# A change to a kernel

A Trainium2 kernel in raw Bass. Each change is traced through the code before it is run; then its result is given, and at the end why.

## The inputs

From the reference program:

~~~python
kernel_name = 'mk_conv_attn_hybrid_d2_conv_nchw384_r2_b8c695'
~~~

The reference program's inputs, by name, type and shape:

~~~text
x: float32 [8, 192, 32, 32]
L0_conv_q_w: float32 [192, 192]
L0_conv_q_gamma: float32 [192]
L0_conv_q_beta: float32 [192]
L0_conv_q_mean: float32 [192]
L0_conv_q_var: float32 [192]
L0_conv_k_w: float32 [192, 192]
L0_conv_k_gamma: float32 [192]
L0_conv_k_beta: float32 [192]
L0_conv_k_mean: float32 [192]
L0_conv_k_var: float32 [192]
L0_conv_v_w: float32 [192, 192]
L0_conv_v_gamma: float32 [192]
L0_conv_v_beta: float32 [192]
L0_conv_v_mean: float32 [192]
L0_conv_v_var: float32 [192]
L0_conv_p_w: float32 [192, 192]
L0_conv_p_gamma: float32 [192]
L0_conv_p_beta: float32 [192]
L0_conv_p_mean: float32 [192]
L0_conv_p_var: float32 [192]
L1_attn_Wq: float32 [192, 192]
L1_attn_Wk: float32 [192, 192]
L1_attn_Wv: float32 [192, 192]
L1_attn_Wo: float32 [192, 192]
L1_attn_bo: float32 [192]
L1_ffn_gate_w: float32 [192, 4]
L1_ffn_gate_b: float32 [4]
L1_ffn_w1: float32 [4, 192, 768]
L1_ffn_b1: float32 [4, 768]
L1_ffn_w2: float32 [4, 768, 192]
L1_ffn_b2: float32 [4, 192]
~~~

## The kernel

This version passes the check below. Parts that the changes do not touch are left out, as marked.

~~~python
# ... lines 1 to 4 stand in the diff
F32 = mybir.dt.float32
F16 = mybir.dt.float16
BF16 = mybir.dt.bfloat16
ALU = mybir.AluOpType
ACT = mybir.ActivationFunctionType
AX = mybir.AxisListType
B, C, N = 8, 192, 1024
P = 128
CC = C // 2
NT = N // P
QB = 512
NB = N // QB
TB = QB // P
TAIL = C - P
GROUPS = 32
SPIKE_HEADS = 8
HEADS, D = 6, C // 6
PAIRS = HEADS // 2
EXPERTS, HID = 4, 4 * C
HC = HID // P
CHUNKS = EXPERTS * HC
QK_PARTS = 3
# ... lines 27 to 37 left out
MAGIC = 1.5 * 2.0 ** 23
# ... lines 39 to 41 left out
K_ID, K_MKQ, K_MQK, K_GRP, K_BLK = 0, P, 2 * P, 3 * P, 3 * P + CC
K_ROW, K_TIE = 3 * P + 2 * CC, 3 * P + 2 * CC + 1
K_COLS = K_TIE + EXPERTS * EXPERTS
FRONT_STEPS, TAIL_STEPS = 53, 33
M_ITEMS = [(b, t, half, pair) for b in range(NB) for t in range(b * TB, (b + 1) * TB)
           for half in range(b + 1) for pair in range(PAIRS)]
E_ITEMS = [(b, pair, kc) for b in range(NB) for pair in range(PAIRS) for kc in range((b + 1) * TB)]
NM, NE = len(M_ITEMS), len(E_ITEMS)
# ... lines 50 to 54 left out
TAIL_AT = ({"wo": 18.5, "residual": 18.5, "norm": 22.5, "turn": 25.5, "high": 26.5, "low": 26.5, "scores": 29.5,
# ... lines 56 to 74 stand in the diff
        self.due = next(part, None)
    def until(self, step):
        while self.due is not None and self.due <= step:
            self.due = next(self.part, None)
    def finish(self):
        while self.due is not None:
            self.due = next(self.part, None)
class Count:
    def __init__(self):
        self.n = 0
    def more(self, n):
        self.n += n
        return self.n
def run_ends():
    return [j for j, (b, pair, kc) in enumerate(E_ITEMS) if kc == (b + 1) * TB - 1]
def build(nc, x_ch, x_tok, consts, w_conv, bn, w_in, w_out, b1, b2, gate_b, out):
    with ExitStack() as ctx:
# ... lines 92 to 98 left out
        def at(s, img, n):
            return img * per_image[s.name] + n
# ... lines 101 to 108 left out
        group = kst[0:CC, K_GRP:K_GRP + CC]
# ... lines 110 to 125 left out
        tmp = sb("tmp", [P, NT * 2 * C], F32)
        xs = sb("xs", [CC + 1, 2, N], F16)
        ai = xs
        kv32 = sb("kv32", [CC, 2, CC], F32)
# ... lines 130 to 139 left out
        qk = qk_all[:, :].rearrange("p (half j n) -> p half j n", half=2, j=QK_PARTS)
# ... lines 141 to 147 left out
        kvi = as16[:, 0:NT * 2 * C].rearrange("p (t c) -> p t c", t=NT)
        qi = as16[0:CC, 2 * NT * C:2 * NT * C + 2 * N].rearrange("p (c n) -> p c n", c=2)
# ... lines 150 to 163 left out
        gn_s = sb("gn_s", [CC, 2], F32)
        gn_d = sb("gn_d", [CC, 2, 4], F32)
        gn_v = sb("gn_v", [CC, 2], F32)
        gn_m = sb("gn_m", [CC, 2], F32)
        gn_b = sb("gn_b", [CC, 2], F32)
        g_st = [sb("g_var", [CC, 2], F32), sb("g_pow", [CC, 2], F32), sb("g_tmp", [CC, 2], F32)]
# ... lines 170 to 201 left out
        ps = ctx.enter_context(nc.psum_tensor("ps", [P, 8, QB], F32))
# ... lines 203 to 212 left out
        bn_ps = sem("bn_ps")
# ... lines 214 to 217 left out
        front_step = sem("front_step", FRONT_STEPS)
        gn_rhs = sem("gn_rhs", 2)
        gn_ps = sem("gn_ps", 2)
        var_ready = sem("var_ready", 2)
# ... lines 222 to 224 left out
        xs_ready = sem("xs_ready", 2)
        q_ps = sem("q_ps", 2 * NB)
        q_relu = sem("q_relu", 2 * NB)
        kv_ps = sem("kv_ps", NT)
        kv_relu = sem("kv_relu", NT)
        q_int = sem("q_int", NB)
        kv_int = sem("kv_int", NT // 2)
# ... lines 232 to 234 left out
        a_int = sem("a_int", NB)
# ... lines 236 to 243 left out
        qk_lo = sem("qk_lo", QK_PARTS * NB)
# ... lines 245 to 255 left out
        e_done = sem("e_done", NE)
        pv_done = sem("pv_done", NE)
        rden_ready = sem("rden_ready", NORM_STEPS * NB * PAIRS)
        o_done = sem("o_done", NB * PAIRS)
# ... lines 260 to 268 left out
        gate_used = sem("gate_used", NB)
# ... lines 270 to 276 left out
        y_used = sem("y_used", NB * EXPERTS)
# ... lines 278 to 288 left out
# ... lines 289 to 297 stand in the diff
                for b in range(NB):
                    tok = slice(b * QB, (b + 1) * QB)
                    sp.wait_ge(qk_hi, at(qk_hi, img, QK_PARTS * (b + 1)))
                    sp.wait_ge(qk_lo, at(qk_lo, img, QK_PARTS * (b + 1)))
# ... lines 302 to 323 left out
            def load_later(i):
                sp.wait_ge(stage_lo, 4 if i == 0 else len(pieces) + i)
# ... lines 326 to 336 stand in the diff
            def project(dst, high, low, cols, tok, tokens_stationary):
                for n, (w, a, c) in enumerate(((win_h, high, 0), (win_l, high, 0), (win_h, low, 0),
# ... lines 339 to 357 left out
            def scores(img, j):
# ... lines 359 to 366 left out
                for a in range(2):
# ... lines 368 to 373 left out
                    if diagonal:
                        for keys in HALVES:
# ... lines 376 to 427 stand in the diff
                                           qi[:, m, b * QB:(b + 1) * QB], start=(n == 0), stop=(n == 1))
# ... lines 429 to 435 stand in the diff
                        mm = pe.matmul(ps[:, 4 + t // 2, (t % 2) * C:(t % 2 + 1) * C],
                                       ai[0:rows, c, t * P:(t + 1) * P], w[0:rows, c, 3 * C:4 * C],
                                       start=(n == 0), stop=(n == 3))
# ... lines 439 to 450 stand in the diff
                    project(ps[:, 4 + i % 4, :], ah, al, slice(COL_QK + j * P, COL_QK + (j + 1) * P),
# ... lines 452 to 458 stand in the diff
                                 slice(COL_V, COL_V + C), slice(t * P, (t + 1) * P), True)
# ... lines 460 to 466 stand in the diff
                    if i == NM // 3:
# ... lines 468 to 493 left out
            def tail(img, b, later):
                when, bank = TAIL_AT[b], 2 + 2 * b
# ... lines 496 to 501 stand in the diff
                    tok = slice(t * P, (t + 1) * P)
                    pe.matmul(dst, o32[:, 0, tok], wo32[:, 0, :], start=True, stop=False)
# ... lines 504 to 516 left out
            def attend(img, later):
                def weigh(j):
                    b, pair, kc = E_ITEMS[j]
                    run = b * PAIRS + pair
                    bank = PV_BANK[run]
                    q0 = max(0, kc - b * TB) * P
                    last = kc == (b + 1) * TB - 1
                    if kc == 0:
                        if run >= 2:
                            pe.wait_ge(o_done, at(o_done, img, run - 1))
                        elif later:
                            pe.wait_ge(h_act, at(h_act, img, 0))
                    pe.wait_ge(e_done, at(e_done, img, j + 1))
                    for a in range(2):
                        mm = pe.matmul(ps[a * 2 * D:(a + 1) * 2 * D, bank, q0:QB],
                                       v32[:, kc * PAIRS + pair, a * D:(a + 2) * D],
# ... lines 533 to 538 stand in the diff
                    if j == 3:
                        if later:
                            pe.wait_ge(y_used, at(y_used, img, 0))
# ... lines 542 to 547 stand in the diff
                def hidden(i):
                    b, n = divmod(i, CHUNKS)
                    if i == 0:
                        pe.wait_ge(o_done, at(o_done, img, NB * PAIRS - 1))
# ... lines 552 to 584 left out
                for i in range(NB * CHUNKS + F_LAG):
# ... lines 586 to 593 left out
# ... lines 594 to 602 stand in the diff
                    for c in range(2):
                        mm = pe.transpose(ps[0:CC + 1, p, n * C + c * CC:n * C + (c + 1) * CC],
# ... lines 605 to 613 stand in the diff
            attend(0, False)
            pe.wait_ge(stage_lo, n_pieces)
            for img in range(B - 1):
                experts(img, Aside(front(img + 1, True)))
                attend(img + 1, True)
# ... lines 619 to 667 stand in the diff
                    act.wait_ge(v_ps, at(v_ps, img, t // 2 + 1))
                    act.activation(v32_heads[:, t * PAIRS:(t + 2) * PAIRS, 0:3:2, :],
# ... lines 670 to 676 stand in the diff
# ... lines 677 to 688 left out
            def high_of_piece(i):
                kind, c0, w = later_pieces[i]
                act.wait_ge(stage_in[1], 16 * (len(pieces) // 2 + i + 1))
                act.activation(wout_h_flat[:, c0:c0 + w], stage[:, 1, 0:w], ACT.Copy, scale=W_SCALE)\
# ... lines 693 to 698 stand in the diff
                    bank = 4 + 2 * (j % 2)
                    scale = float(1 / (A_SCALE * A_SCALE * np.sqrt(D)))
                    if j == 3 and previous is not None:
                        act.wait_ge(h_lo, at(h_lo, img, 0))
                    if j >= N_P32:
                        act.wait_ge(pv_done, at(pv_done, img, j - N_P32 + 1))
                    act.activation(p32[j % N_P32][:, :, q0:QB], ps[:, bank:bank + 2, q0:QB],
                                   ACT.Exp, scale=scale).then_inc(e_done, 1)
                    if j == 4 and previous is not None:
                        store(previous, 1)
                    if previous is None and j in LATER_AT:
# ... lines 710 to 715 stand in the diff
                aside = Aside(tail(img, 1))
                for i in range(NB * CHUNKS):
                    n = i % CHUNKS
                    act.wait_ge(h_ps, at(h_ps, img, i + 1))
                    if i == 0:
                        act.wait_ge(pv_done, at(pv_done, img, NE))
                    if i >= N_H:
                        act.wait_ge(h_lo, at(h_lo, img, i - N_H + 1))
                    act.activation(h32[:, i % N_H, :], ps[:, H_BANK[i], :], ACT.Gelu,
                                   scale=1 / (U_SCALE * W_SCALE), bias=b1_sb[:, n:n + 1])\
                       .then_inc(h_act, 1)
                    if i >= N_H:
                        act.wait_ge(f2_done, at(f2_done, img, i - N_H + 1))
                    elif i == 0 and img == 0:
                        act.wait_ge(stage_lo, n_pieces)
                    act.wait_ge(h_act, at(h_act, img, i + 1))
                    act.activation(h_h[:, i % N_H, :], h32[:, i % N_H, :], ACT.Copy, scale=A_SCALE)\
                       .then_inc(h_hi, 1)
                    aside.until(i)
                    following.until(i)
                    if i == CHUNKS + 4:
                        store(img, 0)
                following.finish()
# ... lines 739 to 741 left out
            for dst, src in ((b1_sb[:, :], b1), (b2_st[:, :], b2), (gb_sb[:, :, :], gate_b),
                             (wo32[:, :, :], w_out[:, CHUNKS * C:].rearrange("p (k c) -> p k c", k=2))):
# ... lines 744 to 750 stand in the diff
                dst = {"head": win_h, "tail": win_t, "out": wout_h_flat}[kind][:, c0:c0 + w]
                act.activation(dst, src, ACT.Copy, scale=W_SCALE).then_inc(stage_hi, 1)
# ... lines 753 to 764 left out
        def _(pool):
# ... lines 766 to 774 left out
            def group_power(img):
                pool.wait_ge(var_ready, at(var_ready, img, 1))
                nc.gpsimd.tensor_tensor(g_st[1][:, :], g_st[0][:, :], minus_half[0:CC, 0:2], ALU.pow)\
                  .then_inc(pow_done, 1)
# ... lines 779 to 792 left out
            def attend(img):
                pool.wait_ge(var_ready, at(var_ready, img, 2))
                nc.gpsimd.tensor_tensor(norm1.pow[:, :], norm1.var[:, :], minus_half[:, 0:NT], ALU.pow)\
                  .then_inc(pow_done, 1)
                spread_keys(img)
                def power_of_tail(b):
# ... lines 799 to 804 stand in the diff
# ... lines 805 to 808 left out
# ... lines 809 to 815 stand in the diff
        @block.vector
        def _(dve):
# ... lines 818 to 842 left out
            def normalized_block(norm, img, src, b, tiles, step, steps, signal):
                for n, t in zip(tiles, range(b * TB, (b + 1) * TB)):
                    V.tensor_scalar(u[:, t, 0:C], src[:, t, :], norm.mean[:, n:n + 1],
                                    norm.rstd[:, n:n + 1], ALU.subtract, ALU.mult).then_inc(step, 1)
# ... lines 847 to 855 stand in the diff
                        V.bn_stats(gn_st[:, c, s, :], xc[:, c, s * 512:(s + 1) * 512]).then_inc(front_step, 1)
# ... lines 857 to 865 stand in the diff
                dve.wait_ge(front_step, at(front_step, img, steps.more(1)))
                V.tensor_tensor(gn_d[:, :, :], gn_d[:, :, :], gn_d[:, :, :], ALU.mult).then_inc(front_step, 1)
                dve.wait_ge(front_step, at(front_step, img, steps.more(1)))
                V.scalar_tensor_tensor(out=gn_d[:, :, :], in0=part[:, :, :, 2], scalar=4 / N,
# ... lines 870 to 908 stand in the diff
                dve.wait_ge(front_step, at(front_step, img, steps.more(1)))
# ... lines 910 to 916 stand in the diff
                    dve.wait_ge(front_step, at(front_step, img, steps.more(1)))
                    V.tensor_scalar(ai[0:CC, :, b * QB:(b + 1) * QB], tx[:, :, b * QB:(b + 1) * QB],
# ... lines 919 to 925 stand in the diff
                    ins = V.scalar_tensor_tensor(
                        out=t1[:, 2 * i:2 * i + 2, :],
                        in0=ps[:, 4 + i, 0:2 * C].rearrange("p (t c) -> p t c", t=2), scalar=1 / SPIKE_SCALE,
# ... lines 929 to 947 stand in the diff
                                           in1=ah[:, :, b * QB:(b + 1) * QB], op0=ALU.mult,
# ... lines 949 to 962 stand in the diff
# ... lines 963 to 980 left out
            def tail(img, b, later):
# ... lines 982 to 1055 left out
                V.scalar_tensor_tensor(out=gate[:, tiles, :], in0=gpr[:, :, :],
                                       scalar=1 / (A_SCALE * W_SCALE),
                                       in1=gt2[:, :, None].broadcast_to(each),
# ... lines 1059 to 1065 stand in the diff
                    bank = PV_BANK[run]
# ... lines 1067 to 1078 left out
                    else:
# ... lines 1080 to 1082 left out
                        for a in range(2):
                            row, h = 3 * a * D, (2 * pair + a) % 4
                            ins = V.tensor_tensor(o32[h * D:(h + 1) * D, pair // 2, :],
# ... lines 1086 to 1091 stand in the diff
                    if run < len(ends) and j >= ends[run] + 3:
# ... lines 1093 to 1095 left out
                    if not later and j - 2 in LATER_AT:
                        i = LATER_AT.index(j - 2)
                        kind, c0, w = later_pieces[i]
                        dve.wait_ge(stage_hi, len(pieces) + i + 1)
# ... lines 1100 to 1105 stand in the diff
                    for part in range(NORM_PARTS):
                        normalize(run, part)
            def experts(img, following):
                def add_expert(y):
                    b, e = divmod(y, EXPERTS)
                    dve.wait_ge(f2_done, at(f2_done, img, (y + 1) * HC))
                    for t in range(TB):
                        n = b * TB + t
                        if y and t == 0:
                            dve.wait_ge(y_used, at(y_used, img, y))
                        ins = V.scalar_tensor_tensor(
                            out=acc[:, n, :], in0=ps[:, 2 + t // 2, (t % 2) * C:(t % 2 + 1) * C],
                            scalar=gate[:, n, e:e + 1], in1=acc[:, n, :], op0=ALU.mult, op1=ALU.add)
                    ins.then_inc(y_used, 1)
                aside = Aside(tail(img, 1, True))
                for i in range(NB * CHUNKS + F_LAG):
                    following.until(i - 0.5)
                    if i >= F_LAG and (i - F_LAG) % HC == HC - 1:
                        add_expert((i - F_LAG) // HC)
                    if i < NB * CHUNKS:
                        if i >= N_H:
                            dve.wait_ge(f2_done, at(f2_done, img, i - N_H + 1))
                        s = i % N_H
                        dve.wait_ge(h_hi, at(h_hi, img, i + 1))
                        V.scalar_tensor_tensor(out=h_l[:, s, :], in0=h32[:, s, :], scalar=A_SCALE,
                                               in1=h_h[:, s, :], op0=ALU.mult, op1=ALU.subtract)\
                         .then_inc(h_lo, 1)
                    aside.until(i)
                    following.until(i)
                following.finish()
            setup = Count()
            def step(ins):
                ins.then_inc(setup_dve, 1)
                dve.wait_ge(setup_dve, setup.more(1))
            def newton(y, v, a, into):
# ... lines 1141 to 1150 stand in the diff
            step(V.tensor_tensor(bn_t[:, 2, :], bn_t[:, 1, :], bn_st[:, :, 0], ALU.mult))
            step(V.tensor_tensor(bn_t[:, 0, :], bn_t[:, 2, :], bn_st[:, :, 2], ALU.mult))
            V.tensor_tensor(bn_t[:, 3, :], bn_st[:, :, 1], bn_t[:, 0, :], ALU.subtract).then_inc(bn_ready, 1)
# ... lines 1154 to 1164 stand in the diff
                step(V.scalar_tensor_tensor(out=three, in0=three, scalar=W_SCALE, in1=ps[0:CC, 0:3, 0:C],
# ... lines 1166 to 1168 left out
                                 ps[CC:CC + 1, 0:3, C:2 * C], SPIKE_SCALE, None, ALU.mult))
# ... lines 1170 to 1176 stand in the diff
            step(V.tensor_scalar(mask_qk[:, :], kst[:, K_MQK:K_MQK + P], MASKED, None, ALU.mult))
            for n, (kind, c0, w) in enumerate(pieces):
                dve.wait_ge(stage_hi, n + 1)
                rows = slice(TAIL, P) if kind == "tail" else slice(0, P)
                hi = {"head": win_h, "tail": win_t, "out": wout_h_flat}[kind][rows, c0:c0 + w]
                lo = {"head": win_l, "tail": win_t, "out": wout_l_flat}[kind][rows, c0:c0 + w]
# ... lines 1183 to 1199 stand in the diff
# ... lines 1200 to 1253 left out
~~~

## The check

Each version is built for the chip and then run in the instruction-level simulator with its race detector on. The run must end, and the outputs must be finite and agree with the reference within bounds. A version can fail by a data race, a semaphore race, a deadlock, NaN or inf, wrong values, a read of memory that it has not written, or a refusal by the build. The simulator fills memory that was never written with NaN and refuses most reads of bytes that still belong to an earlier tile.

## Change 1, to the kernel above

~~~diff
--- before.py
+++ after.py
@@ -1,4 +1,5 @@
 from contextlib import ExitStack
+from itertools import chain
 import numpy as np
 import concourse.bass as bass
 from concourse import mybir
@@ -56,19 +57,30 @@
             "gate": 29.5, "best": 31.5},
            {"wo": 4, "residual": 4, "norm": 6, "turn": 9, "high": 9, "low": 9, "scores": 10,
             "gate": 10, "best": 13})
-FRONT_AT = {"stats": 3, "sums": 4.5, "sums2": 5.5, "variance": 5.5, "clip": 6, "xs": 8.5,
-            "q": 10.5, "q_int": 11.5, "kv": 12.5, "kv_int": 13, "kvm": 16.5, "kvm_split": 17.5,
+FIRST_AT = {"stats": 3, "sums": 4.5, "sums2": 5.5, "variance": 5.5, "clip": 6, "relu": 7.5, "xs": 8.5,
+            "q": 10.5, "q1": 12.5, "q_int": 11.5, "kv": 12.5, "kv_int": 13, "kvm": 16.5, "kvm_split": 17.5,
             "attn": 18.5, "attn_int": 18.5, "p": 19.5, "residual": 19.5, "norm": 22, "turn": 24,
             "high": 25, "low": 25, "qk": 26, "qk_lo": 26, "v": 30, "maxima": 34.5}
+EARLY_AT = {"stats": 0, "sums": 3, "sums2": 4.5, "variance": 4.5, "clip": 7, "relu": 8, "xs": 9.5}
+FRONT_AT = {"q": 4, "q1": 6, "q_int": 5, "kv": 7, "kv_int": 7.5, "kvm": 11, "kvm_split": 12,
+            "attn": 13, "attn_int": 13, "p": 14, "residual": 14, "norm": 16.5, "turn": 18.5,
+            "high": 19.5, "low": 19.5, "qk": 20.5, "qk_lo": 20.5, "v": 24.5, "maxima": 28.5}
 PIECE_AT = (10, 12, 14, 16, 18)
 LATER_AT = (6, 18)
-PER_CHUNK = 2.75
+PER_CHUNK = 2
 NORM_PARTS = 3
 NORM_STEPS = 4
+KVM_BANK = 6
 PV_BANK = (0, 1, 0, 1, 0, 1)
 H_BANK = (0, 6) + tuple(i % 2 for i in range(2, NB * CHUNKS))
-def maximum_step(i):
-    return FRONT_AT["maxima"] + int(2 * i / PER_CHUNK) / 2
+def maximum_step(when, i):
+    return when["maxima"] + int(2 * i / PER_CHUNK) / 2
+def group_bank(img):
+    return 2 if img else 7
+def query_bank(later, b, m):
+    return 6 + m if later else 6 - 2 * b + m
+def key_value_bank(later, t):
+    return 6 + t % 2 if later else 4 + (t + 2) % 4
 class Aside:
     def __init__(self, part):
         self.part = part
@@ -289,9 +301,10 @@
         block = ctx.enter_context(nc.Block())
         @block.sync
         def _(sp):
-            def load(img):
+            def load_channels(img):
                 sp.wait_ge(xs_ready, at(xs_ready, img, 0))
                 sp.dma_start(xc[:, :, :], x_ch[img]).then_inc(x_ch_in, 16)
+            def load_tokens(img):
                 sp.wait_ge(t1_ready, at(t1_ready, img, 0))
                 sp.dma_start(xt[:, :, :], x_tok[img]).then_inc(x_tok_in, 16)
             def spread(img):
@@ -326,11 +339,14 @@
                 kind, c0, w = later_pieces[i]
                 sp.dma_start(stage[:, 1, 0:w], w_out[:, c0:c0 + w]).then_inc(stage_in[1], 16)
             load_later(0)
+            load_channels(1)
             for img in range(B - 1):
                 spread(img)
                 if img == 0:
                     load_later(1)
-                load(img + 1)
+                load_tokens(img + 1)
+                if img + 2 < B:
+                    load_channels(img + 2)
             spread(B - 1)
         @block.tensor
         def _(pe):
@@ -376,52 +392,61 @@
                             mm = pe.matmul(ps[keys, bank, q0:q0 + P], identb[:, keys],
                                            mask_kq[:, :], start=False, stop=True)
                 mm.then_inc(e_ps, 1)
+            def early(img, when):
+                yield when["sums"]
+                pe.wait_ge(gn_rhs, at(gn_rhs, img, 1))
+                if img > 1:
+                    pe.wait_ge(y_used, at(y_used, img - 1, 0))
+                pe.matmul(ps[0:CC, group_bank(img), 0:2], group, gn_s[:, :], start=True, stop=True)\
+                  .then_inc(gn_ps, 1)
+                yield when["sums2"]
+                pe.wait_ge(gn_rhs, at(gn_rhs, img, 2))
+                pe.matmul(ps[0:CC, group_bank(img), 2:4], group, gn_v[:, :], start=True, stop=True)\
+                  .then_inc(gn_ps, 1)
             def front(img, later):
-                yield FRONT_AT["sums"]
-                pe.wait_ge(gn_rhs, at(gn_rhs, img, 1))
-                if later:
-                    pe.wait_ge(e_done, at(e_done, img, 0))
-                pe.matmul(ps[0:CC, 7, 0:2], group, gn_s[:, :], start=True, stop=True)\
-                  .then_inc(gn_ps, 1)
-                yield FRONT_AT["sums2"]
-                pe.wait_ge(gn_rhs, at(gn_rhs, img, 2))
-                pe.matmul(ps[0:CC, 7, 2:4], group, gn_v[:, :], start=True, stop=True)\
-                  .then_inc(gn_ps, 1)
+                when = FRONT_AT if later else FIRST_AT
                 for b in range(NB):
-                    yield FRONT_AT["q"] + 2 * b
+                    yield when["q1" if b else "q"]
                     if b == 0:
                         pe.wait_ge(xs_ready, at(xs_ready, img, 2))
+                        if later:
+                            pe.wait_ge(e_done, at(e_done, img, 0))
                     elif later:
-                        pe.wait_ge(gate_used, at(gate_used, img, 0))
+                        pe.wait_ge(q_relu, at(q_relu, img, 2))
                     for m in range(2):
                         for n, (w, c) in enumerate(((wc_h, 0), (wc_l, 0), (wc_h, 1), (wc_l, 1))):
-                            mm = pe.matmul(ps[0:CC, 6 - 2 * b + m, :], w[0:CC, c, m * CC:(m + 1) * CC],
+                            mm = pe.matmul(ps[0:CC, query_bank(later, b, m), :], w[0:CC, c, m * CC:(m + 1) * CC],
                                            xs[0:CC, c, b * QB:(b + 1) * QB], start=(n == 0), stop=(n == 3))
                         mm.then_inc(q_ps, 1)
                 for t in range(NT):
                     if t % 2 == 0:
-                        yield FRONT_AT["kv"] + t // 2
-                    if t < 4:
+                        yield when["kv"] + t // 2
+                    if later:
+                        pe.wait_ge(*((q_relu, at(q_relu, img, t + 3)) if t < 2 else
+                                     (kv_relu, at(kv_relu, img, t - 1))))
+                    elif t < 4:
                         pe.wait_ge(q_relu, at(q_relu, img, t + 1))
                     else:
                         pe.wait_ge(kv_relu, at(kv_relu, img, t - 3))
                     for n, (w, c) in enumerate(((wc_h, 0), (wc_l, 0), (wc_h, 1), (wc_l, 1))):
                         rows = CC + 1 if c == 0 else CC
-                        mm = pe.matmul(ps[:, 4 + (t + 2) % 4, 0:2 * C], xs[0:rows, c, t * P:(t + 1) * P],
+                        mm = pe.matmul(ps[:, key_value_bank(later, t), 0:2 * C], xs[0:rows, c, t * P:(t + 1) * P],
                                        w[0:rows, c, C:3 * C], start=(n == 0), stop=(n == 3))
                     mm.then_inc(kv_ps, 1)
-                yield FRONT_AT["kvm"] + 0.5
+                yield when["kvm"] + 0.5
                 pe.wait_ge(kv_int, at(kv_int, img, NT // 2))
                 for m in range(2):
                     for t in range(NT):
-                        mm = pe.matmul(ps[0:CC, 4, m * CC:(m + 1) * CC], kvi[:, t, m * CC:(m + 1) * CC],
+                        mm = pe.matmul(ps[0:CC, KVM_BANK, m * CC:(m + 1) * CC], kvi[:, t, m * CC:(m + 1) * CC],
                                        kvi[:, t, C + m * CC:C + (m + 1) * CC],
                                        start=(t == 0), stop=(t == NT - 1))
                 mm.then_inc(kvm_ps, 1)
                 for b in range(NB):
-                    yield FRONT_AT["attn"] + b
+                    yield when["attn"] + b
                     pe.wait_ge(kv_split, at(kv_split, img, 1))
                     pe.wait_ge(q_int, at(q_int, img, b + 1))
+                    if b == 0 and later:
+                        pe.wait_ge(gate_used, at(gate_used, img, 0))
                     for m in range(2):
                         for n, w in enumerate((kv_h, kv_l)):
                             mm = pe.matmul(ps[0:CC, 4 + 2 * b + m, :], w[:, m, :],
@@ -429,7 +454,7 @@
                     mm.then_inc(at_ps, 1)
                 for t in range(NT):
                     if t % TB == 0:
-                        yield FRONT_AT["p"] + t // TB
+                        yield when["p"] + t // TB
                         pe.wait_ge(a_int, at(a_int, img, t // TB + 1))
                     for n, (w, c) in enumerate(((wc_h, 0), (wc_l, 0), (wc_h, 1), (wc_l, 1))):
                         rows = CC + 1 if c == 0 else CC
@@ -439,12 +464,12 @@
                     if t % 2:
                         mm.then_inc(p_ps, 1)
                 for b in range(NB):
-                    yield FRONT_AT["turn"] + b + 0.5
+                    yield when["turn"] + b + 0.5
                     pe.wait_ge(a_ready, at(a_ready, img, b + 1))
                     transpose_block(b, 4 + 2 * b).then_inc(a_tr, 1)
                 for i in range(QK_PARTS * NB):
                     b, j = divmod(i, QK_PARTS)
-                    yield FRONT_AT["qk"] + i // 2 + (0.5 if i % 2 else 0)
+                    yield when["qk"] + i // 2 + (0.5 if i % 2 else 0)
                     pe.wait_ge(al_done, at(al_done, img, 1 if i < 2 else 2))
                     if i >= 4:
                         pe.wait_ge(qk_lo, at(qk_lo, img, i - 3))
@@ -452,7 +477,7 @@
                             slice(b * QB, (b + 1) * QB), False).then_inc(qk_ps, 1)
                 for t in range(NT):
                     if t % 4 == 0:
-                        yield FRONT_AT["v"] + t // 4
+                        yield when["v"] + t // 4
                     if t % 2 == 0:
                         pe.wait_ge(qk_lo, at(qk_lo, img, min(5 + t // 2, QK_PARTS * NB)))
                     mm = project(ps[:, 4 + t // 2, (t % 2) * C:(t % 2 + 1) * C], ah, al,
@@ -460,7 +485,7 @@
                     if t % 2:
                         mm.then_inc(v_ps, 1)
                 for i, (b, t, half, pair) in enumerate(M_ITEMS):
-                    yield maximum_step(i)
+                    yield maximum_step(when, i)
                     if i == 0:
                         pe.wait_ge(heads_in[0], at(heads_in[0], img, whole(heads_in[0])))
                         pe.wait_ge(keys_in[0], at(keys_in[0], img, whole(keys_in[0])))
@@ -496,6 +521,8 @@
                 yield when["wo"]
                 if b:
                     pe.wait_ge(e_done, at(e_done, img, NE))
+                elif img + 1 < B:
+                    pe.wait_ge(var_ready, at(var_ready, img + 1, 1))
                 pe.wait_ge(o_done, at(o_done, img, (b + 1) * PAIRS))
                 for t in range(TB):
                     dst = ps[:, bank + t // 2, (t % 2) * C:(t % 2 + 1) * C]
@@ -533,6 +560,7 @@
                                        p32[j % N_P32][:, a, q0:QB], start=(kc == 0), stop=last)
                     mm.then_inc(pv_done, 1)
                 aside = Aside(tail(img, 0, later))
+                following = Aside(early(img + 1, EARLY_AT) if img + 1 < B else iter(()))
                 for j in range(NE + PV_LAG):
                     if 2 <= j < NE:
                         scores(img, j)
@@ -542,6 +570,7 @@
                         maximum_rows(img, 1, 3)
                     if j >= PV_LAG:
                         weigh(j - PV_LAG)
+                    following.until(j)
                     aside.until(j)
                 aside.finish()
             def experts(img, following):
@@ -594,9 +623,9 @@
                     aside.until(i)
                     following.until(i)
                 following.finish()
-            first = Aside(front(0, False))
+            first = Aside(chain(early(0, FIRST_AT), front(0, False)))
             pe.wait_ge(small_in, 16 * n_small)
-            first.until(FRONT_AT["sums"])
+            first.until(FIRST_AT["sums"])
             pe.wait_ge(bn_ready, 2)
             for what, n in ((bn_t[:, 2, :], 0), (bn_t[:, 3, :], 1)):
                 for p in range(3):
@@ -605,9 +634,9 @@
                                           what[:, 4 * c + 1 + p:4 * c + 2 + p].broadcast_to([CC, CC + 1]),
                                           ident[0:CC, 0:CC])
             mm.then_inc(bn_ps, 1)
-            first.until(FRONT_AT["sums2"])
+            first.until(FIRST_AT["sums2"])
             pe.wait_ge(consts_ready, 1)
-            first.until(FRONT_AT["turn"])
+            first.until(FIRST_AT["turn"])
             pe.wait_ge(stage_lo, len(pieces))
             first.finish()
             pe.wait_ge(b2_ready, 1)
@@ -619,49 +648,53 @@
             experts(B - 1, Aside(iter(())))
         @block.scalar
         def _(act):
+            tx = tmp[0:CC, 0:2 * N].rearrange("p (c n) -> p c n", c=2)
             def rows_of_maxima(img, b, bank):
                 act.wait_ge(mrow_ps, at(mrow_ps, img, b + 1))
                 act.activation(mrow[:, b * QB:(b + 1) * QB], ps[0:2 * HEADS, bank, :], ACT.Copy)\
                    .then_inc(mrow_done, 1)
-            def front(img, later):
-                yield FRONT_AT["xs"] - 1
+            def early(img, when):
+                yield when["relu"]
                 act.wait_ge(gn_ready, at(gn_ready, img, 1))
-                if later:
-                    act.wait_ge(o_done, at(o_done, img, 0))
-                tx = tmp[0:CC, 0:2 * N].rearrange("p (c n) -> p c n", c=2)
+                if img:
+                    act.wait_ge(a_int, at(a_int, img, 0))
                 for c in range(2):
-                    yield FRONT_AT["xs"] - 1 + c
+                    yield when["relu"] + c
                     act.activation(tx[:, c, :], xc[:, c, :], ACT.Relu, scale=g_rstd[:, c:c + 1],
                                    bias=gn_b[:, c:c + 1]).then_inc(x_relu, 1)
+            def front(img, later):
+                when = FRONT_AT if later else FIRST_AT
                 for i in range(2 * NB):
                     b, m = divmod(i, 2)
                     if m == 0:
-                        yield FRONT_AT["q"] + 2 * b
+                        yield when["q1" if b else "q"]
                     act.wait_ge(q_ps, at(q_ps, img, i + 1))
-                    act.activation(tx[:, m, b * QB:(b + 1) * QB], ps[0:CC, 6 - 2 * b + m, :], ACT.Relu,
+                    act.activation(tx[:, m, b * QB:(b + 1) * QB], ps[0:CC, query_bank(later, b, m), :], ACT.Relu,
                                    scale=q_sb[:, m, 0:1], bias=q_sb[:, m, 1:2]).then_inc(q_relu, 1)
                 for t in range(NT):
                     if t % 2 == 0:
-                        yield FRONT_AT["kv"] + t // 2
+                        yield when["kv"] + t // 2
                     if t == 0:
                         act.wait_ge(q_int, at(q_int, img, NB))
+                        if later:
+                            act.wait_ge(o_done, at(o_done, img, 0))
                     act.wait_ge(kv_ps, at(kv_ps, img, t + 1))
-                    act.activation(tmp[:, t * 2 * C:(t + 1) * 2 * C], ps[:, 4 + (t + 2) % 4, 0:2 * C],
+                    act.activation(tmp[:, t * 2 * C:(t + 1) * 2 * C], ps[:, key_value_bank(later, t), 0:2 * C],
                                    ACT.Relu, scale=1 / SPIKE_SCALE).then_inc(kv_relu, 1)
                 for b in range(NB):
-                    yield FRONT_AT["high"] + b
+                    yield when["high"] + b
                     act.wait_ge(a_tr, at(a_tr, img, b + 1))
                     act.activation(ah[:, :, b * QB:(b + 1) * QB], ps[:, 4 + 2 * b:6 + 2 * b, :],
                                    ACT.Copy, scale=U_SCALE).then_inc(ah_done, 1)
                 for i in range(QK_PARTS * NB):
                     b, j = divmod(i, QK_PARTS)
-                    yield FRONT_AT["qk"] + (i + 1) // 2
+                    yield when["qk"] + (i + 1) // 2
                     act.wait_ge(qk_ps, at(qk_ps, img, i + 1))
                     act.activation(qk[:, 0, j, b * QB:(b + 1) * QB], ps[:, 4 + i % 4, :], ACT.Copy,
                                    scale=A_SCALE / (U_SCALE * W_SCALE)).then_inc(qk_hi, 1)
                 for t in range(0, NT, 2):
                     if t % 4 == 0:
-                        yield FRONT_AT["v"] + t // 4
+                        yield when["v"] + t // 4
                     if t == 0:
                         if later:
                             act.wait_ge(pv_done, at(pv_done, img, 0))
@@ -670,7 +703,7 @@
                                    ps[:, 4 + t // 2, 0:2 * C].rearrange("p (g a d) -> p g a d", a=2, d=D),
                                    ACT.Copy,
                                    scale=A_SCALE / (U_SCALE * W_SCALE)).then_inc(v_hi, 1)
-                yield maximum_step(NM // 2 - 1)
+                yield maximum_step(when, NM // 2 - 1)
                 rows_of_maxima(img, 0, 4)
             def store(img, b):
                 act.wait_ge(y_used, at(y_used, img, (b + 1) * EXPERTS))
@@ -693,6 +726,7 @@
                    .then_inc(stage_hi, 1)
             def attend(img, previous=None):
                 aside = Aside(tail(img, 0))
+                following = Aside(early(img + 1, EARLY_AT) if img + 1 < B else iter(()))
                 for j, (b, pair, kc) in enumerate(E_ITEMS):
                     act.wait_ge(e_ps, at(e_ps, img, j + 1))
                     q0 = max(0, kc - b * TB) * P
@@ -710,6 +744,7 @@
                         high_of_piece(LATER_AT.index(j))
                     if j == 3:
                         rows_of_maxima(img, 1, 3)
+                    following.until(j)
                     aside.until(j)
                 aside.finish()
             def experts(img, following):
@@ -744,7 +779,7 @@
                 act.dma_start(dst, src).then_inc(late_in, 16)
             act.wait_ge(setup_dve, 1)
             act.activation(bn_t[:, 1, :], bn_t[:, 0, :], ACT.Sqrt).then_inc(setup_act, 1)
-            first = Aside(front(0, False))
+            first = Aside(chain(early(0, FIRST_AT), front(0, False)))
             for n, (kind, c0, w) in enumerate(pieces):
                 act.wait_ge(stage_in[n % 2], 16 * (n // 2 + 1))
                 src = stage[:, n % 2, 0:w]
@@ -799,6 +834,8 @@
                     pool.wait_ge(var2_ready, at(var2_ready, img, b + 1))
                     nc.gpsimd.tensor_tensor(norm2.pow[:, :], norm2.var[:, :], minus_half[:, 0:TB], ALU.pow)\
                       .then_inc(pow2_done, 1)
+                if img + 1 < B:
+                    group_power(img + 1)
                 power_of_tail(0)
                 pool.wait_ge(pow2_done, at(pow2_done, img, 1))
                 power_of_tail(1)
@@ -809,7 +846,6 @@
             group_power(0)
             for img in range(B - 1):
                 attend(img)
-                group_power(img + 1)
                 gate_exp_of_block_1(img)
             attend(B - 1)
             gate_exp_of_block_1(B - 1)
@@ -847,9 +883,13 @@
                 dve.wait_ge(step, at(step, img, steps.more(TB)))
                 V.tensor_copy(u[:, b * TB:(b + 1) * TB, C:], u[:, b * TB:(b + 1) * TB, P:C])\
                  .then_inc(signal, 1)
-            def front(img, later):
-                steps = Count()
-                yield FRONT_AT["stats"]
+            tx = tmp[0:CC, 0:2 * N].rearrange("p (c n) -> p c n", c=2)
+            def spike(img, steps, dst, t, signal):
+                V.tensor_scalar(t, t, 4.0, MAGIC, ALU.min, ALU.add).then_inc(front_step, 1)
+                dve.wait_ge(front_step, at(front_step, img, steps.more(1)))
+                V.tensor_scalar(dst, t, MAGIC, None, ALU.subtract).then_inc(signal, 1)
+            def early(img, when, steps):
+                yield when["stats"]
                 dve.wait_ge(x_ch_in, at(x_ch_in, img, 16))
                 for c in range(2):
                     for s in range(2):
@@ -857,9 +897,9 @@
                 dve.wait_ge(front_step, at(front_step, img, steps.more(4)))
                 part = gn_st[:, :, :, :].rearrange("p c s (o k) -> p c (s o) k", o=2)
                 V.tensor_reduce(gn_s[:, :], part[:, :, :, 1], AX.X, ALU.add).then_inc(gn_rhs, 1)
-                yield FRONT_AT["sums"]
+                yield when["sums"]
                 dve.wait_ge(gn_ps, at(gn_ps, img, 1))
-                V.tensor_scalar(gn_m[:, :], ps[0:CC, 7, 0:2], 1 / 4, None, ALU.mult).then_inc(front_step, 1)
+                V.tensor_scalar(gn_m[:, :], ps[0:CC, group_bank(img), 0:2], 1 / 4, None, ALU.mult).then_inc(front_step, 1)
                 dve.wait_ge(front_step, at(front_step, img, steps.more(1)))
                 V.tensor_tensor(gn_d[:, :, :], part[:, :, :, 1],
                                 gn_m[:, :, None].broadcast_to([CC, 2, 4]), ALU.subtract).then_inc(front_step, 1)
@@ -870,39 +910,36 @@
                                        in1=gn_d[:, :, :], op0=ALU.mult, op1=ALU.add).then_inc(front_step, 1)
                 dve.wait_ge(front_step, at(front_step, img, steps.more(1)))
                 V.tensor_reduce(gn_v[:, :], gn_d[:, :, :], AX.X, ALU.add).then_inc(gn_rhs, 1)
-                yield FRONT_AT["variance"]
+                yield when["variance"]
                 dve.wait_ge(gn_ps, at(gn_ps, img, 2))
-                V.tensor_scalar(g_st[0][:, :], ps[0:CC, 7, 2:4], 1 / 4, 1e-5, ALU.mult, ALU.add)\
+                V.tensor_scalar(g_st[0][:, :], ps[0:CC, group_bank(img), 2:4], 1 / 4, 1e-5, ALU.mult, ALU.add)\
                  .then_inc(var_ready, 1)
-                yield FRONT_AT["clip"]
+                yield when["clip"]
                 dve.wait_ge(pow_done, at(pow_done, img, 1))
                 refine(img, g_st[0][:, :], g_st[1][:, :], g_st[2][:, :], g_rstd[:, :], front_step, steps)
                 V.scalar_tensor_tensor(out=gn_b[:, :], in0=gn_m[:, :], scalar=-1.0, in1=g_rstd[:, :],
                                        op0=ALU.mult, op1=ALU.mult).then_inc(gn_ready, 1)
-                tx = tmp[0:CC, 0:2 * N].rearrange("p (c n) -> p c n", c=2)
-                def spike(dst, t, signal):
-                    V.tensor_scalar(t, t, 4.0, MAGIC, ALU.min, ALU.add).then_inc(front_step, 1)
-                    dve.wait_ge(front_step, at(front_step, img, steps.more(1)))
-                    V.tensor_scalar(dst, t, MAGIC, None, ALU.subtract).then_inc(signal, 1)
                 for c in range(2):
-                    yield FRONT_AT["xs"] + c
+                    yield when["xs"] + c
                     dve.wait_ge(x_relu, at(x_relu, img, c + 1))
-                    spike(xs[0:CC, c, :], tx[:, c, :], xs_ready)
+                    spike(img, steps, xs[0:CC, c, :], tx[:, c, :], xs_ready)
+            def front(img, later, steps):
+                when = FRONT_AT if later else FIRST_AT
                 for b in range(NB):
-                    yield FRONT_AT["q_int"] + 2 * b
+                    yield when["q_int"] + b * (when["q1"] - when["q"])
                     if b == 0:
                         if later:
                             dve.wait_ge(pv_done, at(pv_done, img, 0))
                     dve.wait_ge(q_relu, at(q_relu, img, 2 * b + 2))
-                    spike(qi[:, :, b * QB:(b + 1) * QB], tx[:, :, b * QB:(b + 1) * QB], q_int)
+                    spike(img, steps, qi[:, :, b * QB:(b + 1) * QB], tx[:, :, b * QB:(b + 1) * QB], q_int)
                 for i in range(NT // 2):
-                    yield FRONT_AT["kv_int"] + i
+                    yield when["kv_int"] + i
                     dve.wait_ge(kv_relu, at(kv_relu, img, 2 * i + 2))
-                    spike(kvi[:, 2 * i:2 * i + 2, :].rearrange("p t c -> p (t c)"),
+                    spike(img, steps, kvi[:, 2 * i:2 * i + 2, :].rearrange("p t c -> p (t c)"),
                           tmp[:, i * 4 * C:(i + 1) * 4 * C], kv_int)
-                yield FRONT_AT["kvm_split"]
+                yield when["kvm_split"]
                 dve.wait_ge(kvm_ps, at(kvm_ps, img, 1))
-                V.tensor_tensor(kv32[:, :, :], ps[0:CC, 4, 0:C].rearrange("p (m e) -> p m e", m=2),
+                V.tensor_tensor(kv32[:, :, :], ps[0:CC, KVM_BANK, 0:C].rearrange("p (m e) -> p m e", m=2),
                                 block_diag[:, None, :].broadcast_to([CC, 2, CC]), ALU.mult).then_inc(front_step, 1)
                 dve.wait_ge(front_step, at(front_step, img, steps.more(1)))
                 V.tensor_copy(kv_h[:, :, :], kv32[:, :, :]).then_inc(front_step, 1)
@@ -910,7 +947,7 @@
                 V.tensor_tensor(kv_l[:, :, :], kv32[:, :, :], kv_h[:, :, :], ALU.subtract)\
                  .then_inc(kv_split, 1)
                 for b in range(NB):
-                    yield FRONT_AT["attn_int"] + b
+                    yield when["attn_int"] + b
                     dve.wait_ge(at_ps, at(at_ps, img, b + 1))
                     V.tensor_scalar(tx[:, :, b * QB:(b + 1) * QB], ps[0:CC, 4 + 2 * b:6 + 2 * b, :],
                                     SPIKE_ATTN, 4.0, ALU.mult, ALU.min).then_inc(front_step, 1)
@@ -919,7 +956,7 @@
                                     MAGIC, MAGIC, ALU.add, ALU.subtract).then_inc(a_int, 1)
                 for i in range(NT // 2):
                     if i % 2 == 0:
-                        yield FRONT_AT["residual"] + i // 2
+                        yield when["residual"] + i // 2
                     if i == 0:
                         dve.wait_ge(x_tok_in, at(x_tok_in, img, 16))
                     dve.wait_ge(p_ps, at(p_ps, img, i + 1))
@@ -929,19 +966,19 @@
                         in1=xt[:, 2 * i:2 * i + 2, :], op0=ALU.mult, op1=ALU.add)
                 ins.then_inc(t1_ready, 1)
                 dve.wait_ge(t1_ready, at(t1_ready, img, 1))
-                yield FRONT_AT["residual"] + 2
+                yield when["residual"] + 2
                 norm_statistics(norm1, img, t1, range(NT), front_step, steps, var_ready)
-                yield FRONT_AT["norm"]
+                yield when["norm"]
                 dve.wait_ge(pow_done, at(pow_done, img, 2))
                 refine(img, norm1.var[:, :], norm1.pow[:, :], norm1.tmp[:, :], norm1.rstd[:, :],
                        front_step, steps)
                 if later:
                     dve.wait_ge(u_tr, at(u_tr, img, 0))
                 for b in range(NB):
-                    yield FRONT_AT["norm"] + b
+                    yield when["norm"] + b
                     normalized_block(norm1, img, t1, b, range(b * TB, (b + 1) * TB), front_step, steps, a_ready)
                 for b in range(NB):
-                    yield FRONT_AT["low"] + b
+                    yield when["low"] + b
                     dve.wait_ge(ah_done, at(ah_done, img, b + 1))
                     V.scalar_tensor_tensor(out=al[:, :, b * QB:(b + 1) * QB],
                                            in0=ps[:, 4 + 2 * b:6 + 2 * b, :], scalar=U_SCALE,
@@ -949,14 +986,14 @@
                                            op1=ALU.subtract).then_inc(al_done, 1)
                 for i in range(QK_PARTS * NB):
                     b, j = divmod(i, QK_PARTS)
-                    yield FRONT_AT["qk_lo"] + (i + 1) // 2
+                    yield when["qk_lo"] + (i + 1) // 2
                     tok = slice(b * QB, (b + 1) * QB)
                     dve.wait_ge(qk_hi, at(qk_hi, img, i + 1))
                     V.scalar_tensor_tensor(out=qk[:, 1, j, tok], in0=ps[:, 4 + i % 4, :],
                                            scalar=A_SCALE / (U_SCALE * W_SCALE), in1=qk[:, 0, j, tok],
                                            op0=ALU.mult, op1=ALU.subtract).then_inc(qk_lo, 1)
                 for i, (b, t, half, pair) in enumerate(M_ITEMS):
-                    yield maximum_step(i)
+                    yield maximum_step(when, i)
                     dve.wait_ge(m_ps, at(m_ps, img, i + 1))
                     width = (t % TB + 1) * P if half == b else QB
                     bank = 4 + 2 * (i % 2)
@@ -1059,7 +1096,7 @@
                                        op0=ALU.mult, op1=ALU.mult).then_inc(tail_step, 1)
                 dve.wait_ge(tail_step, at(tail_step, img, steps.more(1)))
                 assert steps.n == (b + 1) * TAIL_STEPS, steps.n
-            def attend(img, later):
+            def attend(img, later, steps):
                 def normalize(run, part):
                     b, pair = divmod(run, PAIRS)
                     dve.wait_ge(pv_done, at(pv_done, img, run_ends()[run] + 1))
@@ -1086,6 +1123,7 @@
                                                   ps[row:row + D, bank, :], rden[row:row + D, :], ALU.mult)
                         ins.then_inc(o_done, 1)
                 aside = Aside(tail(img, 0, later))
+                following = Aside(early(img + 1, EARLY_AT, steps) if img + 1 < B else iter(()))
                 ends = run_ends()
                 run = 0
                 for j in range(NE):
@@ -1100,6 +1138,7 @@
                         V.scalar_tensor_tensor(out=wout_l_flat[:, c0:c0 + w], in0=stage[:, 1, 0:w], scalar=W_SCALE,
                                                in1=wout_h_flat[:, c0:c0 + w], op0=ALU.mult, op1=ALU.subtract)\
                          .then_inc(stage_lo, 1)
+                    following.until(j)
                     aside.until(j)
                 aside.finish()
                 for run in range(run, len(ends)):
@@ -1141,10 +1180,11 @@
                 step(V.tensor_tensor(a, y, y, ALU.mult))
                 step(V.scalar_tensor_tensor(out=a, in0=a, scalar=-0.5, in1=v, op0=ALU.mult, op1=ALU.mult))
                 step(V.scalar_tensor_tensor(out=into, in0=a, scalar=1.5, in1=y, op0=ALU.add, op1=ALU.mult))
-            first = Aside(front(0, False))
+            steps = Count()
+            first = Aside(chain(early(0, FIRST_AT, steps), front(0, False, steps)))
             dve.wait_ge(rows_in, 16 * n_rows)
             step(V.tensor_scalar(bn_t[:, 0, :], bn_st[:, :, 3], 1e-5, None, ALU.add))
-            first.until(FRONT_AT["stats"])
+            first.until(FIRST_AT["stats"])
             dve.wait_ge(setup_act, 1)
             step(V.reciprocal(bn_t[:, 1, :], bn_t[:, 1, :]))
             newton(bn_t[:, 1, :], bn_t[:, 0, :], bn_t[:, 2, :], bn_t[:, 1, :])
@@ -1154,11 +1194,11 @@
             dve.wait_ge(bn_ready, 1)
             V.tensor_copy(q_sb[:, :, 1], bn_t[:, 3, 0:8:4]).then_inc(bn_ready, 1)
             step(V.tensor_scalar(q_sb[:, :, 0], bn_t[:, 2, 0:8:4], 1 / SPIKE_SCALE, None, ALU.mult))
-            first.until(FRONT_AT["sums"])
+            first.until(FIRST_AT["sums"])
             dve.wait_ge(small_in, 16 * n_small)
             for c in range(2):
                 step(V.tensor_scalar(wc[0:CC, c, 0:C], wc[0:CC, c, 0:C], W_SCALE, None, ALU.mult))
-            first.until(FRONT_AT["clip"])
+            first.until(FIRST_AT["clip"])
             dve.wait_ge(bn_ps, 1)
             for c in range(2):
                 three = wc[0:CC, c, C:].rearrange("p (k n) -> p k n", k=3)
@@ -1170,7 +1210,7 @@
             step(V.tensor_copy(wc_h[:, :, :], wc))
             step(V.tensor_tensor(wc_l[:, :, :], wc, wc_h[:, :, :], ALU.subtract))
             V.memset(gate[:, :, :], 0.0).then_inc(consts_ready, 1)
-            first.until(FRONT_AT["xs"] + 1)
+            first.until(FIRST_AT["xs"] + 1)
             step(V.tensor_copy(ident16[:, :], ident))
             step(V.tensor_copy(identb[:, :], ident))
             step(V.tensor_scalar(mask_kq[:, :], kst[:, K_MKQ:K_MKQ + P], MASKED, None, ALU.mult))
@@ -1183,17 +1223,19 @@
                 V.scalar_tensor_tensor(out=lo, in0=stage[rows, n % 2, 0:w], scalar=W_SCALE, in1=hi,
                                        op0=ALU.mult, op1=ALU.subtract).then_inc(stage_lo, 1)
                 first.until(PIECE_AT[n])
-            first.until(FRONT_AT["maxima"] - 0.5)
+            first.until(FIRST_AT["maxima"] - 0.5)
             dve.wait_ge(late_in, 16 * n_late)
             step(V.tensor_scalar(b2_t[:, :], b2_st[:, :], W_SCALE, None, ALU.mult))
             step(V.tensor_scalar(b2_st[:, :], b2_st[:, :], W_SCALE, None, ALU.mult))
             step(V.tensor_scalar(b2_t[:, :], b2_t[:, :], kst[0:2, K_ROW:K_ROW + 1], None, ALU.mult))
             V.tensor_tensor(b2_sb[0:2, :], b2_st[:, :], b2_t[:, :], ALU.subtract).then_inc(b2_ready, 1)
             first.finish()
-            attend(0, False)
+            steps = Count()
+            attend(0, False, steps)
             for img in range(B - 1):
-                experts(img, Aside(front(img + 1, True)))
-                attend(img + 1, True)
+                experts(img, Aside(front(img + 1, True, steps)))
+                steps = Count()
+                attend(img + 1, True, steps)
             experts(B - 1, Aside(iter(())))
 def constants():
     k = np.zeros((P, K_COLS), np.float32)
~~~

### Trace

**Step 1. Hunks in order.**
- Imports `chain`. The tables split into FIRST_AT, EARLY_AT and FRONT_AT. PER_CHUNK goes 2.75 → 2. Helpers name PSUM banks: group 7 or 2, later q 6/7, later kv 6/7, kvm 6.
- SP: `load` splits into `load_channels` (xc, xs_ready, x_ch_in) and `load_tokens` (xt, t1_ready, x_tok_in), and channels go one image ahead.
- PE: the group sums move to `early`. `front` gets new banks and waits, and the kvm and attn banks and gate_used move. `tail` b=0 waits on var_ready. `attend` runs `early(img+1)`.
- ACT: relu into tx moves to `early` with a wait on a_int. The o_done wait moves to the first kv relu.
- Pool: `group_power(img+1)` moves inside attend.
- DVE: statistics through xs move to `early`. `spike` is hoisted and `steps` is passed in. The setup calls use FIRST_AT.

**Step 2. Does the channel prefetch overwrite xc or block SP?**
`load_channels(1)` waits xs_ready ≥ 2. Those increments follow x_relu, so both the DVE statistics and the ACT relu of image 0 have read xc. It needs stage_lo ≥ 4 before it, which DVE produces in setup. A middle trip, img=3: `load_tokens(4)` waits for t1 of images 0..3, and `load_channels(5)` waits xs_ready ≥ 10, which is image 4 spiked inside attend(3). Then spread(4) follows. The last, img=6, loads tokens 7 and skips channels 8. x_ch_in has one transfer in flight at a time, since its wait sits behind the previous consumer. The initial load stands in omitted lines.

**Step 3. Do the asides reach their ends?**
NE = 12+24 = 36, and the EARLY_AT dues end at 10.5, so `following.until(j)` exhausts `early` without a finish. `chain` carries the first image from early's last yield into front's first. In the DVE, `steps = Count()` is made before attend(img) and passed to early(img+1), then to front(img+1), so front_step runs 0..53 for one image across both. The fresh Count comes only after experts. Arguments are bound at the call, so rebinding `steps` does not disturb the generator.

**Step 4. Group sums in bank 2.**
In attend(k), scores use banks 4–7, weighing uses 0/1, `maximum_rows(img, 1, 3)` uses 3, and tail 0 uses 2/3 from 18.5. Earlier readers of bank 2 are the DVE's add_expert. For img=k+1>1 the PE waits y_used ≥ 8k, which covers images 0..k-1. For img=1 the earlier users are the setup transposes, read by the DVE before consts_ready, on which the PE waited. The second sum waits gn_rhs 2, issued after the gn_m read completed, so there is no bank collision. Tail 0 then waits `var_ready` at 2(k+1)+1, which is the read of columns 2:4. The bank is closed at both ends.

**Step 5. Does early lock the engines?**
At j=3 the DVE waits gn_ps 1. The PE issues it at j=3 after scores(3), which depends only on earlier exponentials. gn_rhs 2 leaves the DVE in that same segment. The PE's second sum comes at j=5, and the DVE variance is at j=5. Pool has finished norm1's power and spread_keys, then waits var_ready for the new image. The DVE clip at j=7 takes pow_done, and ACT relu at j=8, 9 takes gn_ready. PV run 2 needs o_done 1, which the DVE gives at j=8; that is after variance and does not feed it. pow_done order remains group, norm1, group, norm1. power_of_tail(0) comes later than group_power, and its var2_ready is issued near 18.5. No cycle.

**Step 6. Later q in banks 6/7 at step 4.**
H_BANK[1] is 6. Is its Gelu read over? Image k's scores are covered by e_done. hidden(4) reuses bank 0 after item 2, whose h_act 3 implies item 1's h_act 2, ACT being in order; the exact wait is in omitted lines. q b=1 waits q_relu 2, so both banks are read. kv t=0 waits q_relu 3 (bank 6), t=1 waits 4 (bank 7), t=2 waits kv_relu 1, and t=7 waits kv_relu 6. Each is the last reader of that bank.

**Step 7. Cycles in the new pace.**
PE q 4, q1 6, kv 7..10; ACT the same; DVE q_int 5 and 7. ACT kv at 7 waits q_int 2, which the DVE issues at step 7 after q_relu 4 from ACT step 6. The DVE's h_hi 8 is issued by ACT before its aside at 7. PE kv t=2 at 8 needs kv_relu 1 from ACT step 7. kvm at 11.5 waits kv_int 4, with DVE dues 7.5..10.5. attn at 13 waits gate_used, with tail 1's gate due at 10. Maxima run from 28.5 by halves, and item 35 lands at 46 < 48. ACT's row copy at 37 and PE's item 18 at 38 differ by one step; hidden(38) needs only ACT item 36 for its bank. No cycle appears.

**Step 8. kvm and attn banks.**
kvm in bank 6 follows kv_int 4, hence all kv_relu. attn b=0 in 4/5 waits gate_used, ending tail 1's use. attn b=1 in 6/7 follows kv_split, so the DVE's read of KVM_BANK is over. Writer and reader both name KVM_BANK.

**Step 9. tmp and xs during attend.**
ai is xs. The new xs write at j=9.5 follows image k's p matmuls, whose p_ps the DVE awaited for the residual. tx is rows 0:96, columns 0:2048 of tmp. Its last DVE use is a_int, which ACT awaits. q relu overwrites tx only after q_ps, itself after xs_ready.
The old code also awaited o_done before writing tx. Does softmax scratch such as rden share tmp? Its declaration is left out. The wait now guards the kv relu, which is the first write past row 95 and column 2047. If the scratch sits there, the move is exact; if it sits within tx, ACT at j=8 races the normalising. The printed lines show no overlap.

**Step 10. as16 earlier.**
qi is now written at step 5 instead of 11.5. The guard pv_done(img,0) is kept. Tail 1's PE read of o32 runs near then, but its allocation is separate as far as printed.

**Step 11. Operands and precision.**
No new operand forms appear: the ACT and DVE reads of PSUM stay one input each, and Pool touches SBUF only. No space is added.

**Step 12. Weighing.**
No certain fault was found. The riskiest new access is the ACT relu into tmp during attention. It is ordered by a_int against the old tx, and the relocated o_done covers the rest. If this fails, a data race there is the likeliest form, with a hang from the tighter pacing second. The forecast is a pass.

Verdict before the run: it passes the check (chance of passing: 75 in 100).

### Result

The version passed the check. It also gave the right result on a Trainium2 chip.

## Why change 1 passed

A near version failed with a data race:

~~~text
PsumBankConflict: PSUM bank conflict (core 0): DVE READ(ps) and the earlier PE WRITE(ps) both use PSUM bank 2, partitions 0-31, and nothing orders them: the earlier instruction is PE instruction #13 and engine DVE is only synchronized with PE instructions through #1.
Prior Instruction I-447 :  PE Matmult out=[dt.float32@ps_set+1312:[[4096, 97], [1, 96]]] in=[dt.float32@kst_set:[[593, 96], [1, 96]], dt.float32@bn_t_set+31:[[32, 96], [0, 97]]] start_tensor_calc=True stop_tensor_calc=True is_transpose=True tile_size=(128, 128) tile_position=(0, 0)  update:S[bn_ps]++1
[cut]
~~~

From that version to this one:

~~~diff
--- before.py
+++ after.py
@@ -71,9 +71,11 @@
 NORM_PARTS = 3
 NORM_STEPS = 4
-GROUP_BANK, KVM_BANK = 2, 6
+KVM_BANK = 6
 PV_BANK = (0, 1, 0, 1, 0, 1)
 H_BANK = (0, 6) + tuple(i % 2 for i in range(2, NB * CHUNKS))
 def maximum_step(when, i):
     return when["maxima"] + int(2 * i / PER_CHUNK) / 2
+def group_bank(img):
+    return 2 if img else 7
 def query_bank(later, b, m):
     return 6 + m if later else 6 - 2 * b + m
@@ -396,9 +398,9 @@
                 if img > 1:
                     pe.wait_ge(y_used, at(y_used, img - 1, 0))
-                pe.matmul(ps[0:CC, GROUP_BANK, 0:2], group, gn_s[:, :], start=True, stop=True)\
+                pe.matmul(ps[0:CC, group_bank(img), 0:2], group, gn_s[:, :], start=True, stop=True)\
                   .then_inc(gn_ps, 1)
                 yield when["sums2"]
                 pe.wait_ge(gn_rhs, at(gn_rhs, img, 2))
-                pe.matmul(ps[0:CC, GROUP_BANK, 2:4], group, gn_v[:, :], start=True, stop=True)\
+                pe.matmul(ps[0:CC, group_bank(img), 2:4], group, gn_v[:, :], start=True, stop=True)\
                   .then_inc(gn_ps, 1)
             def front(img, later):
@@ -898,5 +900,5 @@
                 yield when["sums"]
                 dve.wait_ge(gn_ps, at(gn_ps, img, 1))
-                V.tensor_scalar(gn_m[:, :], ps[0:CC, GROUP_BANK, 0:2], 1 / 4, None, ALU.mult).then_inc(front_step, 1)
+                V.tensor_scalar(gn_m[:, :], ps[0:CC, group_bank(img), 0:2], 1 / 4, None, ALU.mult).then_inc(front_step, 1)
                 dve.wait_ge(front_step, at(front_step, img, steps.more(1)))
                 V.tensor_tensor(gn_d[:, :, :], part[:, :, :, 1],
@@ -911,5 +913,5 @@
                 yield when["variance"]
                 dve.wait_ge(gn_ps, at(gn_ps, img, 2))
-                V.tensor_scalar(g_st[0][:, :], ps[0:CC, GROUP_BANK, 2:4], 1 / 4, 1e-5, ALU.mult, ALU.add)\
+                V.tensor_scalar(g_st[0][:, :], ps[0:CC, group_bank(img), 2:4], 1 / 4, 1e-5, ALU.mult, ALU.add)\
                  .then_inc(var_ready, 1)
                 yield when["clip"]
~~~

The place that could most easily break is the group sum of image 0. On PE, `first.until(FIRST_AT["sums"])` issues that sum. PE then goes straight on to the setup transposes into `ps[0:CC + 1, p, ...]`, with p = 0 to 2, and no wait on the DVE's read of the sum is printed between them. The DVE reads the sum into `gn_m` after `gn_ps` 1 alone.

The near version had `GROUP_BANK` = 2 for every image. Its message names a DVE read of bank 2 that is synchronized only through PE #1, against PE #13, which updates `bn_ps`. The count fits: the sum is likely #1, and 2 × 3 × 2 = 12 transposes make #2 to #13. Offset 1312 is bank 2, column 288, so the bytes differ from columns 0:2 and the bank is what conflicts. The PSUM page also guards by bank × quadrant. The read is likely the `gn_m` one.

Here `return 2 if img else 7` puts image 0 in bank 7, outside banks 0 to 2. The query matmuls that next take bank 7 wait for `xs_ready` 2, which follows both DVE reads. Later images use bank 2. Image 1 comes after `consts_ready`, and from image 2 on `pe.wait_ge(y_used, at(y_used, img - 1, 0))` covers the expert reads. The `var_ready` wait holds back tail 0.

The trace in hindsight. Step 4 decided the bank question for images 1 and later, and its `y_used` 8k recounts correctly. It skipped image 0 in bank 7, the very case the near version broke, so the reasons for the pass are incomplete.

Step 1 is false in saying that the attn banks move: `ps[0:CC, 4 + 2 * b + m, :]` stands unchanged, and only the kvm bank and the `gate_used` wait move.

Step 3 is false in "The fresh Count comes only after experts": one also stands after `first.finish()`, before `attend(0, False, steps)` and before any experts.

Step 6 rested on a left-out wait for `hidden(4)`. Step 7's pacing rested partly on left-out PE lines. Steps 9 and 10 rested on left-out declarations of the softmax scratch and `o32`. The passing run reports no race or hang there in the simulator; the chip run shows only a right result.

To carry over. When a PSUM result moves to another bank, check the first image apart from the steady loop: list the setup writes to that bank which the producer engine issues before the reader is known to have finished, at any column.
